# A change to a kernel

A Trainium2 kernel in raw Bass for eight cores. Each change is traced through the code before it is run; then its result is given, and at the end why.

## The inputs

From the reference program:

~~~python
kernel_name = 'mk_recurrent_d1_jaxref_1024_2ee045'
def setup_inputs(seed: int = 0):
    np.random.seed(seed)
    _w = jnp.asarray
    def _L0_attn_setup():
        import jax, jax.numpy as jnp
        import numpy as np
        import math
        H = 16
        N_EMBD = 1024
        EPS = 1e-05
        key = jax.random.key(seed)
        ks = jax.random.split(key, 6)
        B, T, C = (2, 2048, 1024)
        x = jax.random.normal(ks[0], (B, T, C), dtype=jnp.float32)
        s = 0.02
        Wq = jax.random.normal(ks[1], (C, N_EMBD), dtype=jnp.float32) * s
        Wk = jax.random.normal(ks[2], (C, N_EMBD), dtype=jnp.float32) * s
        Wv = jax.random.normal(ks[3], (C, N_EMBD), dtype=jnp.float32) * s
        Wo = jax.random.normal(ks[4], (N_EMBD, C), dtype=jnp.float32) * s
        return {'x': x, 'Wq': Wq, 'bq': jnp.zeros((N_EMBD,), jnp.float32), 'Wk': Wk, 'bk': jnp.zeros((N_EMBD,), jnp.float32), 'Wv': Wv, 'bv': jnp.zeros((N_EMBD,), jnp.float32), 'Wo': Wo, 'bo': jnp.zeros((C,), jnp.float32), 'gamma': jnp.ones((C,), jnp.float32), 'beta': jnp.zeros((C,), jnp.float32)}
    _L0_attn_in = _L0_attn_setup()
    def _L0_ffn_setup():
        import jax, jax.numpy as jnp
        import numpy as np
        DIM = 1024
        HIDDEN = 3072
        SCALE = 1.0 / 127.0
        def _dequant(w_int, dtype):
            return w_int.astype(dtype) * jnp.asarray(SCALE, dtype)
        key = jax.random.key(seed)
        k_x, k_g, k_u, k_d = jax.random.split(key, 4)
        x = jax.random.normal(k_x, (4, 2048, DIM), dtype=jnp.float32)
        w_gate = jax.random.randint(k_g, (HIDDEN, DIM), -127, 128, dtype=jnp.int32)
        w_up = jax.random.randint(k_u, (HIDDEN, DIM), -127, 128, dtype=jnp.int32)
        w_down = jax.random.randint(k_d, (DIM, HIDDEN), -127, 128, dtype=jnp.int32)
        return {'x': x, 'w_gate': w_gate, 'w_up': w_up, 'w_down': w_down}
    _L0_ffn_in = _L0_ffn_setup()
    _d = {
        "L0_attn_x": _L0_attn_in["x"],
        "L0_attn_Wq": _L0_attn_in["Wq"],
        "L0_attn_bq": _L0_attn_in["bq"],
        "L0_attn_Wk": _L0_attn_in["Wk"],
        "L0_attn_bk": _L0_attn_in["bk"],
        "L0_attn_Wv": _L0_attn_in["Wv"],
        "L0_attn_bv": _L0_attn_in["bv"],
        "L0_attn_Wo": _L0_attn_in["Wo"],
        "L0_attn_bo": _L0_attn_in["bo"],
        "L0_attn_gamma": _L0_attn_in["gamma"],
        "L0_attn_beta": _L0_attn_in["beta"],
        "L0_ffn_w_gate": _L0_ffn_in["w_gate"],
        "L0_ffn_w_up": _L0_ffn_in["w_up"],
        "L0_ffn_w_down": _L0_ffn_in["w_down"],
    }
    _x0 = _d["L0_attn_x"]
    _d["L0_attn_x"] = jax.random.normal(jax.random.fold_in(jax.random.key(seed), 1), (16, 2048, 1024), dtype=_x0.dtype)
    del _x0
    return _d
~~~

## The kernel

This version passes the check below. Parts that the changes do not touch are left out, as marked.

~~~python
import numpy as np
import ml_dtypes
from contextlib import ExitStack
import concourse.bass as bass
import concourse.mybir as mybir
from concourse.bass_utils import run_bass_kernel_spmd
F32 = mybir.dt.float32
BF16 = mybir.dt.bfloat16
I32 = mybir.dt.int32
AF = mybir.ActivationFunctionType
AL = mybir.AluOpType
AX = mybir.AxisListType
NB = 2
T = 2048
D = 1024
HID = 3072
NHC = 24
NHG = 8
def A(t, off, dims):
    return bass.AP(t, off, [list(d) for d in dims])
def build_program():
    nc = bass.Bass("TRN2", target_bir_lowering=False)
    x_in = nc.dram_tensor("x", [NB, T, D], F32, kind="ExternalInput")
# ... lines 24 to 31 stand in the diff
    heads_in = nc.dram_tensor("heads", [128, 128], BF16, kind="ExternalInput")
    pick_in = nc.dram_tensor("pick", [128, 2], F32, kind="ExternalInput")
    idf_in = nc.dram_tensor("identf", [128, 128], F32, kind="ExternalInput")
    y_out = nc.dram_tensor("y", [NB, T, D], F32, kind="ExternalOutput")
    scr_gu = nc.dram_tensor("scr_gu", [NHC, 128, 2048], BF16)
    scr_wd = nc.dram_tensor("scr_wd", [NHC // 2, 128, 2048], BF16)
    scr_wo = nc.dram_tensor("scr_wo", [2, 128, 8, D], BF16)
    scr_o = nc.dram_tensor("scr_o", [2, NB, D, T], BF16)
    ctx = ExitStack()
    def SB(n, s, d):
        return ctx.enter_context(nc.sbuf_tensor(n, s, d))
    def PS(n, s, d):
        return ctx.enter_context(nc.psum_tensor(n, s, d))
    def sem(n):
        return ctx.enter_context(nc.semaphore(n))
    MEM = SB("mem", [128, 204 * 256], F32)
    tri_s = SB("tri_s", [128, 128], F32)
    idf_s = SB("idf_s", [128, 128], F32)
    one_f = SB("one_f", [128, 128], F32)
# ... lines 51 to 57 stand in the diff
        o = int(kb * 256)
        return MEM[:, o:o + n]
    def b16(kb, n):
        o = int(kb * 256)
        return MEM[:, o:o + n // 2].bitcast(BF16)
    XN = b16(0, 16 * T)
    xn4 = XN.rearrange("p (h dc t) -> p h dc t", h=2, dc=8)
    def xn(part, dc, lo, n):
        o = (part * 8 + dc) * T + lo
        return XN[:, o:o + n]
    xt = [f32(128 + 4 * i, 1024) for i in range(3)]
    xnt = [f32(140 + 4 * i, 1024) for i in range(2)]
    st6 = [tiny[:, 0:12], tiny[:, 12:24]]
    mv = [tiny[:, 24:26], tiny[:, 26:28]]
    lnv = [tiny[:, 28:29], tiny[:, 29:30]]
    rs = [tiny[:, 30:31], tiny[:, 31:32]]
# ... lines 74 to 93 stand in the diff
    PK = tiny[:, 54:56]
    NEGM = [tiny[:, 56:58], tiny[:, 58:60]]
    AVB, SUMB, PJ = pb[4], pb[5], [pb[6], pb[7]]
# ... lines 97 to 102 left out
    vecs = [gamb, betb, bob]
# ... lines 104 to 114 left out
    wgu = [b16(184, 2048), b16(188, 2048), b16(152, 2048), b16(156, 2048)]
    wdt = [b16(192, 2048), b16(196, 2048)]
    ld_const = sem("ld_const")
    v_const = sem("v_const")
    ld_x = [sem("ld_x%d" % i) for i in range(3)]
    v_bn = sem("v_bn")
    v_mv = sem("v_mv")
    a_ln = sem("a_ln")
    a_rs = sem("a_rs")
    v_xn = sem("v_xn")
# ... lines 125 to 138 stand in the diff
    t_n = sem("t_n")
    v_rd = sem("v_rd")
    v_x = sem("v_x")
    t_x = sem("t_x")
# ... lines 143 to 149 stand in the diff
    t_av = sem("t_av")
    a_fl = sem("a_fl")
# ... lines 152 to 158 stand in the diff
    ld_ot = [sem("ld_ot0"), sem("ld_ot1")]
    t_op = sem("t_op")
    v_oe = sem("v_oe")
# ... lines 162 to 181 left out
    STEPS = [(qb, a) for qb in range(4) for a in range(0, 4 * qb + 4, 2)]
    ND = len(STEPS)
    PER_B = ND * NHG
    def tiles(d):
        qb, a = STEPS[d]
        out = []
        for st in (a, a + 1):
            lo = max(qb * 512, st * 128)
            for hh in range(2):
                out.append((st, hh, lo, qb * 512 + 512 - lo))
        return out
    def diag(d):
        qb, a = STEPS[d]
        return a >= 4 * qb
    def fill(pair, b, first):
# ... lines 197 to 210 left out
        for gi, g in enumerate(groups):
            total = 48 if g[0] == "v" else 24
            cost = 0.5 if g[0] == "v" else 1.0
            for m in range(total):
                seq.append((cost, ("F", g, m, m + 1, m + 1 == total)))
                if m == total // 2 and 1 <= gi <= 8:
                    seq.append((0, ("N", pair, gi - 1)))
                if m == total // 2 and gi == 9:
                    seq.append((0, ("X", pair)))
            if gi == 3 and pair + 1 < NHG:
                seq.append((0, ("W", "k", pair + 1, 0)))
            if gi == 7:
                if pair + 1 < NHG:
                    seq.append((0, ("W", "q", pair + 1, 0)))
        if len(groups) == 8:
            seq += [(1e-3, ("N", pair, 7)), (1e-3, ("X", pair))]
        return seq
    def joined(events):
        out = []
        for e in events:
            if e[0] == "F" and out and out[-1][0] == "F" and out[-1][1] == e[1] and out[-1][3] == e[2]:
                out[-1] = ("F", e[1], out[-1][2], e[3], e[4])
            else:
                out.append(e)
        return out
    def attention_order(b):
# ... lines 237 to 242 stand in the diff
        def flush():
# ... lines 244 to 254 stand in the diff
                seq = [(0, ("W", "o", k, 0))] + seq
            mm = [s for s in seq if s[0] != 1e-3]
            tail = [s[1] for s in seq if s[0] == 1e-3]
# ... lines 258 to 269 stand in the diff
                    spent += mm[at][0]
                    part.append(mm[at][1])
                    at += 1
                for e in joined(part):
# ... lines 274 to 287 stand in the diff
    NW = [len(w) for w in WITEMS]
    def w_source(e):
        if e[1] == "o":
            return A(wo_in, e[2] * D, [[8 * D, 128], [1, D]])
        if e[1] == "v":
            return A(wv_in, (e[2] * 2 + e[3]) * 131072, [[1024, 128], [1, 1024]])
        return A(wqk_in, ({"q": 0, "k": 1}[e[1]] * NHG + e[2]) * 131072, [[1024, 128], [1, 1024]])
    kq_done, v_done = [], []
    g = 0
    for b in range(NB):
        at = {}
        for e in ORDER[b]:
            if e[0] == "F" and e[4]:
                g += 1
                at[e[1]] = g
        kq_done.append([at[("q", k, 3)] for k in range(NHG)])
        v_done.append([at[("v", k // 2, 7)] for k in range(NHG)])
    LASTD = [max(d for d in range(ND) if STEPS[d][0] == qb) for qb in range(4)]
    DIAGS = sum(diag(d) for d in range(ND))
    def mk_done(J):
        return 4 * (J // ND * DIAGS + sum(diag(d) for d in range(J % ND)))
    with nc.Block() as block:
        @block.sync
        def _(e):
            for dst, src in ((tri_s, tri_in), (heads_s, heads_in), (pick_s, pick_in),
                             (idf_s, idf_in), (bqk_s, bqk_in)):
                e.dma_start(out=dst[:, :], in_=src[:, :]).then_inc(ld_const, 16)
            iw = 0
            for b in range(NB):
                if b:
                    e.wait_ge(v_o2, b * 16)
# ... lines 319 to 325 stand in the diff
                    if tt >= 3:
                        e.wait_ge(v_xn, n - 2)
                    e.dma_start(out=xt[n % 3], in_=A(x_in, (b * T + tt * 128) * D,
# ... lines 329 to 335 stand in the diff
                        if nload == 4:
                            break
                for tt in range(tt + 1, 16):
                    n = b * 16 + tt
                    e.wait_ge(v_xn, n - 2)
                    e.dma_start(out=xt[n % 3], in_=A(x_in, (b * T + tt * 128) * D,
                                                     [[D, 128], [1, D]])).then_inc(ld_x[n % 3], 16)
                q = b * 32
                wo_n = 0
                for ev in ORDER[b]:
# ... lines 346 to 357 stand in the diff
                    if ev[0] == "E2":
                        k, qb = ev[1], ev[2]
# ... lines 360 to 366 stand in the diff
                e.wait_ge(st_o[0], (b + 1) * 16 * 32)
                e.wait_ge(st_o[1], (b + 1) * 16 * 32)
                e.wait_ge(t_av, (b + 1) * PER_B)
                e.wait_ge(st_wo, 8 * 32)
                for i in range(3):
                    e.dma_start(out=vecs[i], in_=A(vec_in, i * D, [[0, 128], [1, D]])).then_inc(ld_vec, 16)
                for p in range(2):
                    e.dma_start(out=wosl[p], in_=A(scr_wo, p * D * D,
                                                   [[8 * D, 128], [1, 8 * D]])).then_inc(ld_wo, 16)
                for tt in range(16):
# ... lines 377 to 379 left out
                    for p in range(2):
                        e.dma_start(out=ofm[p][s].rearrange("p (dc j) -> p dc j", dc=8),
                                    in_=A(scr_o, (p * NB + b) * D * T + tt * 128,
                                          [[T, 128], [128 * T, 8], [1, 128]])).then_inc(ld_ot[s], 16)
                e.wait_ge(v_s, (b + 1) * 16)
                if b == 0:
                    e.wait_ge(cast_w, 16 * 9)
                for tb in range(8):
                    for hc in range(NHC):
# ... lines 389 to 392 left out
                        e.dma_start(out=wgu[s], in_=A(scr_gu, hc * 128 * 2048,
                                                      [[2048, 128], [1, 2048]])).then_inc(ld_gu[s], 16)
                    for h2 in range(NHC // 2):
# ... lines 396 to 399 left out
                        elif n >= 2:
                            e.wait_ge(t_dl, (b * 8 + tb) * 4)
                        e.dma_start(out=wdt[s], in_=A(scr_wd, h2 * 128 * 2048,
                                                      [[2048, 128], [1, 2048]])).then_inc(ld_wd[s], 16)
                    for s in range(2):
                        tt = tb * 2 + s
                        n = b * 16 + tt
                        if n >= 2:
                            e.wait_ge(v_o2, n - 1)
                        e.dma_start(out=xt2[s], in_=A(x_in, (b * T + tt * 128) * D,
# ... lines 410 to 466 stand in the diff
            e.wait_ge(v_const, 4)
            r = 0
            nn = 0
            J = 0
            q = 0
            iw = 0
            need_rd = [0, 0]
            need_neg = [0, 0]
            w_at = {"k": 0, "q": 0, "v": 0, "o": 0}
            for b in range(NB):
                for tt in range(16):
                    n = b * 16 + tt
                    e.wait_ge(v_xn, n + 1)
                    for g in range(2):
# ... lines 481 to 485 left out
                        for j in range(4):
                            dc = g * 4 + j
                            ins = e.transpose(pb[m % 6][:, j * 128:(j + 1) * 128],
# ... lines 489 to 491 left out
                for ev in ORDER[b]:
                    if ev[0] == "W":
                        iw += 1
                        w_at[ev[1]] = iw
                    elif ev[0] == "F":
# ... lines 497 to 505 stand in the diff
                            half, mm = divmod(m, 24)
                            wp, xp = ((0, 0), (0, 1), (1, 0))[mm // 8]
                            dc = mm % 8
                            if kind == "v":
                                ins = e.matmul(bank[:, half * 256:half * 256 + 256],
                                               xn(xp, dc, (2 * i + half) * 128, 128),
                                               WS["v"][wp][:, dc * 256:dc * 256 + 256],
                                               start=(mm == 0), stop=(mm == 23))
                            else:
                                ins = e.matmul(bank[:, 0:512], WS[kind][wp][:, dc * 128:dc * 128 + 128],
                                               xn(xp, dc, i * 512, 512), start=(mm == 0), stop=(mm == 23))
                        if last:
                            ins.then_inc(t_pj, 1)
                            r += 1
# ... lines 520 to 525 stand in the diff
                        need_rd[x] = nn
# ... lines 527 to 533 stand in the diff
                        need_neg[x] = nx
                    elif ev[0] == "S":
                        _, k, d = ev
                        (K0, K1), (Q0, Q1) = KQ[k % 2]
                        if d == 0:
                            e.wait_ge(v_pl, kq_done[b][k])
                        for t0 in (0, 2):
                            if J:
                                e.wait_ge(a_ex, 4 * (J - 1) + t0 + 2)
                            for i, (kx, qx) in enumerate(((K0, Q0), (K0, Q1), (K1, Q0))):
                                for t in (t0, t0 + 1):
                                    st, hh, lo, N = tiles(d)[t]
                                    rr = slice(hh * 64, hh * 64 + 64)
                                    ins = e.matmul(pb[t][:, 0:N], kx[rr, st * 128:st * 128 + 128],
                                                   qx[rr, lo:lo + N], start=(i == 0), stop=(i == 2),
                                                   tile_position=(hh * 64, 0))
                                    if i == 2:
                                        ins.then_inc(t_sc, 1)
                        J += 1
                    elif ev[0] == "AV":
                        _, k, d = ev
                        ja = b * PER_B + k * ND + d
                        qb, a = STEPS[d]
                        Vh, Vl = V[(k // 2) % 2]
                        last = d + 1 == ND or STEPS[d + 1][0] != qb
                        if a == 0:
# ... lines 560 to 562 left out
                            e.wait_ge(v_pl, v_done[b][k])
                        for t0 in (0, 2):
                            e.wait_ge(v_pp, 4 * ja + t0 + 2)
                            for i in range(5):
                                for t in (t0, t0 + 1):
                                    st, hh, lo, N = tiles(d)[t]
# ... lines 569 to 578 left out
                        ins.then_inc(t_av, 1)
# ... lines 580 to 599 left out
                for tb in range(8):
                    t0 = tb * 256
                    for hc in range(NHC):
# ... lines 603 to 605 left out
                        for gu in range(2):
# ... lines 607 to 613 left out
                            for xp in range(2):
                                for dc in range(8):
                                    ins = e.matmul(pb[2 * gu + s][:, 0:256],
                                                   wgu[n % 4][:, (gu * 8 + dc) * 128:(gu * 8 + dc + 1) * 128],
                                                   xn(xp, dc, t0, 256), start=(xp == 0 and dc == 0),
# ... lines 619 to 623 left out
                    for hc in range(NHC):
# ... lines 625 to 628 left out
                        for t2 in range(2):
                            for oh in range(2):
                                for p in range(2):
                                    ins = e.matmul(pb[t2 * 2 + oh][:, 0:512],
# ... lines 633 to 641 left out
        def _(e):
            e.wait_ge(v_const, 4)
            J = 0
# ... lines 645 to 650 stand in the diff
                        n = b * 16 + i
                        e.wait_ge(v_mv, n + 1)
                        if n >= 2:
                            e.wait_ge(v_xn, n - 1)
                        e.activation(lnv[n % 2], mv[n % 2][:, 1:2], AF.Ln, bias=EPS).then_inc(a_ln, 1)
                        e.wait_ge(a_ln, n + 1)
                        e.activation(rs[n % 2], lnv[n % 2], AF.Exp, scale=-0.5).then_inc(a_rs, 1)
                    if i >= 2:
                        tt = i - 2
                        for g in range(2):
                            m = tt * 2 + g
                            e.wait_ge(t_tr, b * 32 + m + 1)
                            e.activation(xn4[:, 0, g * 4:g * 4 + 4, tt * 128:(tt + 1) * 128],
# ... lines 664 to 702 stand in the diff
                        e.wait_ge(t_av, b * PER_B + ev[1] * ND + LASTD[ev[2]] + 1)
                        if q:
# ... lines 705 to 709 left out
                        e.activation(LI[q % 2], LN, AF.Exp, scale=-1.0).then_inc(a_li, 1)
                        q += 1
                    elif ev[0] == "E2":
                        n = b * 32 + ev[1] * 4 + ev[2]
# ... lines 714 to 720 stand in the diff
                    if b or tt:
                        e.wait_ge(a_sqc, b * 16 + tt)
                    e.activation(sqc, s_tile(tt), AF.Square,
# ... lines 724 to 727 left out
                e.activation(rc16, rc16, AF.Exp, scale=-0.5).then_inc(a_rsc, 1)
                e.wait_ge(v_s, (b + 1) * 16)
                e.wait_ge(t_op, (b + 1) * 32)
                for tb in range(8):
                    for hc in range(NHC):
# ... lines 733 to 737 left out
                        e.activation(sil[s], pb[s][:, 0:256], AF.Silu, scale=1.0 / 127.0).then_inc(a_sil, 1)
# ... lines 739 to 741 left out
                        e.activation(hact[0][:, hc * 256:(hc + 1) * 256], hfl[s], AF.Copy).then_inc(a_hh, 1)
                    for t2 in range(2):
                        tt = tb * 2 + t2
                        n = b * 16 + tt
                        for h in range(2):
# ... lines 747 to 749 left out
                            e.activation(gt[:, h * 512:(h + 1) * 512], pb[t2 * 2 + h][:, 0:512], AF.Silu,
                                         scale=1.0 / 127.0).then_inc(a_g, 1)
                        e.wait_ge(v_o2, n + 1)
                        e.dma_start(out=A(y_out, (b * T + tt * 128) * D, [[D, 128], [1, D]]),
# ... lines 754 to 757 left out
        def _(e):
# ... lines 759 to 761 left out
            e.memset(NEGM[0], 0.0).then_inc(v_const, 1)
            e.wait_ge(ld_const, 80)
            J = 0
# ... lines 765 to 770 stand in the diff
                    if i < 16:
                        n = b * 16 + i
                        e.wait_ge(ld_x[n % 3], 16 * (n // 3 + 1))
                        for g in range(2):
                            if n >= 2:
                                e.wait_ge(v_mv, n - 1)
                            e.bn_stats(st6[n % 2][:, 6 * g:6 * g + 6],
                                       xt[n % 3][:, g * 512:(g + 1) * 512]).then_inc(v_bn, 1)
# ... lines 779 to 782 left out
                    if 1 <= i <= 16:
# ... lines 784 to 787 left out
                        e.tensor_scalar(xnt[n % 2], xt[n % 3], mv[n % 2][:, 0:1], rs[n % 2],
                                        AL.subtract, AL.mult).then_inc(v_xn, 1)
                    if i >= 2:
                        tt = i - 2
                        for g in range(2):
                            m = tt * 2 + g
                            e.wait_ge(a_hi, b * 32 + m + 1)
# ... lines 795 to 826 stand in the diff
                        x = (r - 1) % 2
                        e.wait_ge(t_n, nn + 1)
                        nx = b * NHG + pair
                        if i == 0 and nx:
                            e.wait_ge(v_x, 4 * nx)
                        e.reduce_max(KM[0][:, i:i + 1], PJ[x][:, 0:512], axis=AX.X).then_inc(v_rd, 1)
                        nn += 1
                        if i == 7:
                            e.wait_ge(v_rd, nn)
                            if nx:
                                e.wait_ge(t_x, nx)
                            e.reduce_max(MX, KM[0].rearrange("p (w c) -> p w c", w=2), axis=AX.X).then_inc(v_x, 1)
# ... lines 839 to 845 stand in the diff
                        nx = b * NHG + ev[1]
                        x = (r - 1) % 2
                        e.wait_ge(t_x, nx + 1)
                        if nx >= 2:
                            e.wait_ge(a_ex, 4 * ND * (nx - 1))
# ... lines 851 to 879 stand in the diff
                    e.wait_ge(t_op, b * 32 + n + 1)
                    e.tensor_add(s_tile(tt)[:, oh * 512:(oh + 1) * 512], pb[n % 4][:, 0:512],
                                 bob[:, oh * 512:(oh + 1) * 512]).then_inc(v_oe, 1)
                e.wait_ge(v_oe, 32 * (b + 1))
                for tt in range(16):
                    e.reduce_sum(suc[:, tt:tt + 1], s_tile(tt), axis=AX.X).then_inc(v_sumc, 1)
# ... lines 886 to 891 left out
                e.scalar_tensor_tensor(m2c, ssqc, 1.0 / 1024.0, m2c, AL.mult, AL.subtract).then_inc(v_stc, 1)
# ... lines 893 to 895 left out
                for tt in range(16):
                    a = s_tile(tt)
                    e.tensor_scalar(a, a, negmuc[:, tt:tt + 1], rc16[:, tt:tt + 1],
                                    AL.add, AL.mult).then_inc(v_n2, 1)
# ... lines 900 to 904 left out
                for tb in range(8):
                    for hc in range(NHC):
# ... lines 907 to 913 left out
                        e.scalar_tensor_tensor(hfl[s], pb[2 + s][:, 0:256], 1.0 / 127.0, sil[s],
                                               AL.mult, AL.mult).then_inc(v_h, 1)
# ... lines 916 to 936 left out
def kernel(L0_attn_x, L0_attn_Wq, L0_attn_bq, L0_attn_Wk, L0_attn_bk,
           L0_attn_Wv, L0_attn_bv, L0_attn_Wo, L0_attn_bo,
           L0_attn_gamma, L0_attn_beta,
           L0_ffn_w_gate, L0_ffn_w_up, L0_ffn_w_down):
    f32 = np.float32
    x = np.ascontiguousarray(np.asarray(L0_attn_x, dtype=f32))
    tri = np.triu(np.ones((128, 128), dtype=f32))
    heads = np.zeros((128, 128), dtype=f32)
    heads[0:64, 0:64] = 1.0
    heads[64:128, 64:128] = 1.0
    pick = np.zeros((128, 2), dtype=f32)
    pick[0, 0] = 1.0
    pick[64, 1] = 1.0
    def by_pair(w):
        return np.asarray(w, dtype=f32).reshape(8, 128, NHG, 128).transpose(2, 1, 0, 3)
    wqk = np.ascontiguousarray(np.stack([by_pair(w) for w in (L0_attn_Wq, L0_attn_Wk)]))
# ... lines 953 to 962 stand in the diff
    wgu = np.ascontiguousarray(np.stack([by_chunk(L0_ffn_w_gate), by_chunk(L0_ffn_w_up)], axis=2)
# ... lines 964 to 970 stand in the diff
        m = dict(base)
        m["x"] = np.ascontiguousarray(x[2 * c:2 * c + 2])
        in_maps.append(m)
    nc = _get_nc()
    res = run_bass_kernel_spmd(nc, in_maps, core_ids=list(range(8)))
    out = np.concatenate([r["y"].reshape(2, T, D) for r in res.results], axis=0)
    return out.astype(np.float32)
~~~

## The check

Each version is built for the chip and then run in the instruction-level simulator with its race detector on. The run must end, and the outputs must be finite and agree with the reference within bounds. A version can fail by a data race, a semaphore race, a deadlock, NaN or inf, wrong values, a read of memory that it has not written, or a refusal by the build. The simulator fills memory that was never written with NaN and refuses most reads of bytes that still belong to an earlier tile.

## Change 1, to the kernel above

~~~diff
--- before.py
+++ after.py
@@ -24,8 +24,8 @@
     wqk_in = nc.dram_tensor("wqk", [2, NHG, 128, 8, 128], F32, kind="ExternalInput")
     wv_in = nc.dram_tensor("wv", [NHG // 2, 2, 128, 4, 256], F32, kind="ExternalInput")
     wo_in = nc.dram_tensor("wo", [128, 8, D], F32, kind="ExternalInput")
-    bqk_in = nc.dram_tensor("bqk", [128, 16], F32, kind="ExternalInput")
-    vec_in = nc.dram_tensor("vecs", [4, D], F32, kind="ExternalInput")
+    bqk_in = nc.dram_tensor("bqkv", [128, 24], F32, kind="ExternalInput")
+    vec_in = nc.dram_tensor("vecs", [3, D], F32, kind="ExternalInput")
     wgu_in = nc.dram_tensor("wgu", [NHC, 128, 2 * 8 * 128], I32, kind="ExternalInput")
     wd_in = nc.dram_tensor("wd", [NHC // 2, 128, 2 * D], I32, kind="ExternalInput")
     tri_in = nc.dram_tensor("tri", [128, 128], F32, kind="ExternalInput")
@@ -51,7 +51,7 @@
     heads_s = SB("heads_s", [128, 128], BF16)
     one_b = SB("one_b", [128, 64], BF16)
     pick_s = SB("pick_s", [128, 2], F32)
-    bqk_s = SB("bqk_s", [128, 16], F32)
+    bqk_s = SB("bqk_s", [128, 24], F32)
     tiny = SB("tiny", [128, 64], F32)
     pb = [PS("pb%d" % i, [128, 512], F32) for i in range(8)]
     def f32(kb, n):
@@ -74,20 +74,18 @@
     EPS = tiny[:, 32:33]
     KQ = [[[b16(64 + 16 * s + 8 * w + 4 * p, T) for p in range(2)] for w in range(2)] for s in range(2)]
     V = [[b16(96 + 16 * s + 8 * p, 4096) for p in range(2)] for s in range(2)]
-    PT = [f32(128 + 2 * i, 512) for i in range(4)]
+    PT = [[f32(128 + 2 * i, 512) for i in range(4)], [f32(kb, 512) for kb in (176, 178, 196, 198)]]
     PH = [[b16(136 + 4 * s + i, 512) for i in range(4)] for s in range(2)]
     PL = [[b16(144 + 4 * s + i, 512) for i in range(4)] for s in range(2)]
     WS = {"k": [b16(152, 1024), b16(154, 1024)], "q": [b16(156, 1024), b16(158, 1024)],
           "v": [b16(160, 2048), b16(164, 2048)], "o": [b16(200, 1024), b16(202, 1024)]}
     WST = [f32(168, 1024), f32(172, 1024)]
-    EV = [f32(176, 512), f32(178, 512)]
     SQ = [b16(180, 512), b16(181, 512)]
     LN = f32(182, 512)
     LI = [f32(184, 512), f32(186, 512)]
     O32 = [f32(188, 512), f32(190, 512)]
     OH = [b16(192, 512), b16(193, 512)]
     OL = [b16(194, 512), b16(195, 512)]
-    BV = f32(196, 1024)
     KM = [tiny[:, 34:42], tiny[:, 42:50]]
     MX = tiny[:, 50:52]
     COL = tiny[:, 52:53]
@@ -125,14 +123,12 @@
     t_tr = sem("t_tr")
     a_hi = sem("a_hi")
     v_lo = sem("v_lo")
-    ld_bv = sem("ld_bv")
     cast_w = sem("cast_w")
     ld_w = [sem("ld_w0"), sem("ld_w1")]
-    p_wh = sem("p_wh")
-    p_w = sem("p_w")
+    a_wh = sem("a_wh")
+    v_w = sem("v_w")
     st_wo = sem("st_wo")
     t_pj = sem("t_pj")
-    v_pe = sem("v_pe")
     a_sq = sem("a_sq")
     a_ev = sem("a_ev")
     v_pl = sem("v_pl")
@@ -143,7 +139,7 @@
     v_neg = sem("v_neg")
     t_sc = sem("t_sc")
     a_ex = sem("a_ex")
-    p_mk = sem("p_mk")
+    v_mk = sem("v_mk")
     a_ph = sem("a_ph")
     v_ph = sem("v_ph")
     v_pp = sem("v_pp")
@@ -152,7 +148,7 @@
     a_li = sem("a_li")
     v_ml = sem("v_ml")
     a_oh = sem("a_oh")
-    p_ol = sem("p_ol")
+    v_ol = sem("v_ol")
     st_o = [sem("st_o0"), sem("st_o1")]
     ld_vec = sem("ld_vec")
     ld_wo = sem("ld_wo")
@@ -237,6 +233,8 @@
         ev = []
         late = []
         def put(e):
+            if e[0] == "F" and e[4]:
+                flush()
             ev.append(e)
             if e[0] == "F" and e[4]:
                 late.append(("G", e[1]))
@@ -244,11 +242,12 @@
             ev.extend(late)
             late.clear()
         for e in joined([e for _, e in fill(0, b, True)]):
-            if e[0] == "F" and e[4] and len(late):
+            if e[0] == "N":
                 flush()
             put(e)
         flush()
         ev.append(("S", 0, 0))
+        ends = []
         for k in range(NHG):
             seq = fill(k + 1, b, False) if k + 1 < NHG else []
             if b == 0:
@@ -258,12 +257,13 @@
             total = sum(c for c, _ in mm)
             at = 0
             spent = 0.0
-            last = ND - 4
+            last = ND - 5 if tail else ND - 4
             for d in range(ND):
                 j = k * ND + d + 1
                 if j < PER_B:
                     ev.append(("S", j // ND, j % ND))
-                    flush()
+                ev.extend(ends)
+                ends.clear()
                 part = []
                 goal = total * (d + 1) / (last + 1)
                 while at < len(mm) and (spent < goal - 1e-9 or d >= last):
@@ -274,14 +274,14 @@
                     if e[0] == "N":
                         flush()
                     put(e)
-                if tail and d >= ND - 3:
-                    flush()
+                flush()
+                if tail and d in (ND - 4, ND - 2):
                     ev.append(tail.pop(0))
                 ev.append(("AV", k, d))
                 if d + 1 == ND or STEPS[d + 1][0] != STEPS[d][0]:
                     ev.append(("E", k, STEPS[d][0]))
-                    late.append(("E2", k, STEPS[d][0]))
-        flush()
+                    ends.append(("E2", k, STEPS[d][0]))
+        ev.extend(ends)
         return ev
     ORDER = [attention_order(b) for b in range(NB)]
     WITEMS = [[e for e in ORDER[b] if e[0] == "W"] for b in range(NB)]
@@ -319,7 +319,6 @@
                     e.wait_ge(t_dl, b * 32)
                     e.wait_ge(st_y[0], 128 * b)
                     e.wait_ge(st_y[1], 128 * b)
-                e.dma_start(out=BV, in_=A(vec_in, 3 * D, [[0, 128], [1, D]])).then_inc(ld_bv, 16)
                 nload = 0
                 for tt in range(16):
                     n = b * 16 + tt
@@ -329,7 +328,7 @@
                                                      [[D, 128], [1, D]])).then_inc(ld_x[n % 3], 16)
                     if tt >= 2 and nload < 6:
                         if iw >= 2:
-                            e.wait_ge(p_w, iw - 1)
+                            e.wait_ge(v_w, iw - 1)
                         e.dma_start(out=WST[iw % 2], in_=w_source(WITEMS[b][nload])).then_inc(ld_w[iw % 2], 16)
                         iw += 1
                         nload += 1
@@ -346,12 +345,12 @@
                     if ev[0] == "W":
                         ahead = 2 + WITEMS[b].index(ev)
                     if ev[0] == "W" and nload < NW[b] and nload <= ahead:
-                        e.wait_ge(p_w, iw - 1)
+                        e.wait_ge(v_w, iw - 1)
                         e.dma_start(out=WST[iw % 2], in_=w_source(WITEMS[b][nload])).then_inc(ld_w[iw % 2], 16)
                         iw += 1
                         nload += 1
                     if ev[0] == "W" and ev[1] == "o":
-                        e.wait_ge(p_w, sum(NW[:b]) + WITEMS[b].index(ev) + 1)
+                        e.wait_ge(v_w, sum(NW[:b]) + WITEMS[b].index(ev) + 1)
                         for p in range(2):
                             e.dma_start(out=A(scr_wo, p * D * D + ev[2] * D, [[8 * D, 128], [1, D]]),
                                         in_=WS["o"][p]).then_inc(st_wo, 16)
@@ -360,7 +359,7 @@
                         e.wait_ge(a_oh, q + 1)
                         e.dma_start(out=A(scr_o, (b * D + k * 128) * T + qb * 512, [[T, 128], [1, 512]]),
                                     in_=OH[q % 2]).then_inc(st_o[q % 2], 16)
-                        e.wait_ge(p_ol, q + 1)
+                        e.wait_ge(v_ol, q + 1)
                         e.dma_start(out=A(scr_o, ((NB + b) * D + k * 128) * T + qb * 512, [[T, 128], [1, 512]]),
                                     in_=OL[q % 2]).then_inc(st_o[q % 2], 16)
                         q += 1
@@ -410,57 +409,20 @@
                                                       [[D, 128], [1, D]])).then_inc(ld_x2[s], 16)
         @block.gpsimd
         def _(e):
-            iw = 0
-            q = 0
-            J = 0
-            mk = 0
-            wo_n = 0
             ncast = 0
-            pj = 0
-            e.wait_ge(ld_const, 80)
-            for b in range(NB):
-                for ev in ORDER[b]:
-                    if ev[0] == "W":
-                        hi, lo = WS[ev[1]]
-                        if ev[1] == "v":
-                            hi, lo = [t[:, ev[3] * 1024:ev[3] * 1024 + 1024] for t in (hi, lo)]
-                        e.wait_ge(ld_w[iw % 2], 16 * (iw // 2 + 1))
-                        if ev[1] == "o":
-                            e.wait_ge(st_wo, 32 * wo_n)
-                            wo_n += 1
-                        else:
-                            e.wait_ge(t_pj, pj)
-                        e.tensor_copy(hi, WST[iw % 2]).then_inc(p_wh, 1)
-                        e.wait_ge(p_wh, iw + 1)
-                        e.tensor_sub(lo, WST[iw % 2], hi).then_inc(p_w, 1)
-                        iw += 1
-                    elif ev[0] == "F" and ev[4]:
-                        pj += 1
-                    elif ev[0] == "S":
-                        d = ev[2]
-                        if diag(d):
-                            for t in range(4):
-                                e.wait_ge(a_ex, 4 * J + t + 1)
-                                e.tensor_tensor(PT[t][:, 0:128], PT[t][:, 0:128], tri_s[:, :],
-                                                AL.mult).then_inc(p_mk, 1)
-                        if b == 0 and d == 4 and ncast < 9:
-                            for _ in range(2 if ncast < 8 else 1):
-                                i = ncast
-                                if i < 6:
-                                    e.dma_start(out=A(scr_gu, i * 4 * 262144, [[2048, 512], [1, 2048]]),
-                                                in_=A(wgu_in, i * 4 * 262144, [[2048, 512], [1, 2048]])).then_inc(cast_w, 16)
-                                else:
-                                    i -= 6
-                                    e.dma_start(out=A(scr_wd, i * 4 * 262144, [[2048, 512], [1, 2048]]),
-                                                in_=A(wd_in, i * 4 * 262144, [[2048, 512], [1, 2048]])).then_inc(cast_w, 16)
-                                ncast += 1
-                        J += 1
-                    elif ev[0] == "E2":
-                        e.wait_ge(a_oh, q + 1)
-                        if q >= 2:
-                            e.wait_ge(st_o[q % 2], 32 * (q // 2))
-                        e.tensor_sub(OL[q % 2], O32[q % 2], OH[q % 2]).then_inc(p_ol, 1)
-                        q += 1
+            for ev in ORDER[0]:
+                if ev[0] == "S" and ev[2] == 4:
+                    e.wait_ge(a_ex, 4 * (ev[1] * ND + ev[2]) + 4)
+                    for _ in range(2 if ncast < 8 else 1):
+                        i = ncast
+                        if i < 6:
+                            e.dma_start(out=A(scr_gu, i * 4 * 262144, [[2048, 512], [1, 2048]]),
+                                        in_=A(wgu_in, i * 4 * 262144, [[2048, 512], [1, 2048]])).then_inc(cast_w, 16)
+                        elif i < 9:
+                            i -= 6
+                            e.dma_start(out=A(scr_wd, i * 4 * 262144, [[2048, 512], [1, 2048]]),
+                                        in_=A(wd_in, i * 4 * 262144, [[2048, 512], [1, 2048]])).then_inc(cast_w, 16)
+                        ncast += 1
         @block.tensor
         def _(e):
             e.wait_ge(ld_const, 80)
@@ -497,9 +459,10 @@
                         _, (kind, idx, i), m0, m1, last = ev
                         bank = PJ[r % 2]
                         if m0 == 0:
-                            e.wait_ge(p_w, w_at[kind])
+                            e.wait_ge(v_w, w_at[kind])
                             if r >= 2:
-                                e.wait_ge(v_pe, r - 1)
+                                e.wait_ge(a_ev, r - 1)
+                                e.wait_ge(v_pl, r - 1)
                             e.wait_ge(v_rd, need_rd[r % 2])
                             e.wait_ge(v_neg, need_neg[r % 2])
                         for m in range(m0, m1):
@@ -520,6 +483,8 @@
                     elif ev[0] == "N":
                         x = (r - 1) % 2
                         e.wait_ge(a_sq, nn + 1)
+                        e.wait_ge(a_ev, r)
+                        e.wait_ge(v_pl, r)
                         e.matmul(PJ[x][:, 0:512], heads_s[:, :], SQ[nn % 2],
                                  start=True, stop=True).then_inc(t_n, 1)
                         nn += 1
@@ -527,7 +492,8 @@
                     elif ev[0] == "X":
                         x = (r - 1) % 2
                         e.wait_ge(v_rd, nn)
-                        e.wait_ge(v_pe, r)
+                        e.wait_ge(a_ev, r)
+                        e.wait_ge(v_pl, r)
                         nx = b * NHG + ev[1] + 1
                         e.wait_ge(v_x, 4 * nx)
                         e.matmul(PJ[x][:, 0:2], one_f[:, :], PK, start=True, stop=True).then_inc(t_x, 1)
@@ -645,6 +611,9 @@
             q = 0
             r = 0
             nn = 0
+            iw = 0
+            wo_n = 0
+            e.wait_ge(ld_const, 80)
             for b in range(NB):
                 for i in range(18):
                     if i < 16:
@@ -664,39 +633,55 @@
                                          pb[m % 6][:, 0:512].rearrange("p (dc j) -> p dc j", dc=4),
                                          AF.Copy).then_inc(a_hi, 1)
                 for ev in ORDER[b]:
-                    if ev[0] == "F" and ev[4]:
+                    if ev[0] == "W":
+                        hi = WS[ev[1]][0]
+                        if ev[1] == "v":
+                            hi = hi[:, ev[3] * 1024:ev[3] * 1024 + 1024]
+                        e.wait_ge(ld_w[iw % 2], 16 * (iw // 2 + 1))
+                        if ev[1] == "o":
+                            e.wait_ge(st_wo, 32 * wo_n)
+                            wo_n += 1
+                        else:
+                            e.wait_ge(t_pj, r)
+                        e.activation(hi, WST[iw % 2], AF.Copy).then_inc(a_wh, 1)
+                        iw += 1
+                    elif ev[0] == "F" and ev[4]:
                         kind, idx, i = ev[1]
-                        e.wait_ge(v_pe, r + 1)
+                        e.wait_ge(t_pj, r + 1)
                         if kind == "v":
-                            dst = V[idx % 2][0][:, i * 512:(i + 1) * 512]
+                            e.activation(V[idx % 2][0][:, i * 512:(i + 1) * 512], PJ[r % 2][:, 0:512],
+                                         AF.Copy).then_inc(a_ev, 1)
                         else:
-                            dst = KQ[idx % 2]["kq".index(kind)][0][:, i * 512:(i + 1) * 512]
+                            c = (8 if kind == "k" else 0) + idx
+                            e.activation(KQ[idx % 2]["kq".index(kind)][0][:, i * 512:(i + 1) * 512],
+                                         PJ[r % 2][:, 0:512], AF.Identity,
+                                         bias=bqk_s[:, c:c + 1]).then_inc(a_ev, 1)
                             if nn >= 2:
                                 e.wait_ge(t_n, nn - 1)
-                            e.activation(SQ[nn % 2], EV[r % 2], AF.Square).then_inc(a_sq, 1)
+                            e.activation(SQ[nn % 2], PJ[r % 2][:, 0:512], AF.Square,
+                                         bias=bqk_s[:, c:c + 1]).then_inc(a_sq, 1)
                             nn += 1
-                        e.activation(dst, EV[r % 2], AF.Copy).then_inc(a_ev, 1)
                         r += 1
                     elif ev[0] == "S":
                         _, k, d = ev
                         if d == 0:
                             e.wait_ge(v_neg, b * NHG + k + 1)
+                        if J >= 2:
+                            e.wait_ge(t_av, J - 1)
+                            e.wait_ge(v_pp, 4 * (J - 1))
                         for t in range(4):
                             st, hh, lo, N = tiles(d)[t]
                             e.wait_ge(t_sc, 4 * J + t + 1)
-                            if J:
-                                e.wait_ge(v_pp, 4 * (J - 1) + t + 1)
-                            e.activation(PT[t][:, 0:N], pb[t][:, 0:N], AF.Exp,
-                                         bias=NEGM[k % 2][:, hh:hh + 1]).then_inc(a_ex, 1)
-                            if t % 2:
-                                N0 = tiles(d)[t - 1][3]
+                            e.activation(PT[J % 2][t][:, 0:N], pb[t][:, 0:N], AF.Exp,
+                                         bias=NEGM[k % 2][:, hh:hh + 1], scale=0.125).then_inc(a_ex, 1)
+                            if t >= 2:
+                                t1 = 2 * (t - 2)
+                                N1 = tiles(d)[t1][3]
                                 if diag(d):
-                                    e.wait_ge(p_mk, mk_done(J) + t)
+                                    e.wait_ge(v_mk, mk_done(J) + t1 + 1)
                                 else:
-                                    e.wait_ge(a_ex, 4 * J + t)
-                                if J >= 2:
-                                    e.wait_ge(t_av, J - 1)
-                                e.activation(PH[J % 2][t - 1][:, 0:N0], PT[t - 1][:, 0:N0],
+                                    e.wait_ge(a_ex, 4 * J + t1 + 1)
+                                e.activation(PH[J % 2][t1][:, 0:N1], PT[J % 2][t1][:, 0:N1],
                                              AF.Copy).then_inc(a_ph, 1)
                         J += 1
                     elif ev[0] == "E":
@@ -714,7 +699,8 @@
                         e.wait_ge(v_ml, n + 1)
                         if n >= 2:
                             e.wait_ge(st_o[n % 2], 32 * (n // 2))
-                        e.activation(OH[n % 2], O32[n % 2], AF.Copy).then_inc(a_oh, 1)
+                        e.activation(OH[n % 2], O32[n % 2], AF.Identity,
+                                     bias=bqk_s[:, 16 + ev[1]:17 + ev[1]]).then_inc(a_oh, 1)
                 e.wait_ge(ld_vec, 48 * (b + 1))
                 for tt in range(16):
                     e.wait_ge(v_oe, b * 32 + 2 * tt + 2)
@@ -765,6 +751,8 @@
             q = 0
             r = 0
             rl = 0
+            iw = 0
+            qo = 0
             nn = 0
             for b in range(NB):
                 for i in range(18):
@@ -795,32 +783,27 @@
                             e.tensor_sub(xn4[:, 1, g * 4:g * 4 + 4, tt * 128:(tt + 1) * 128],
                                          pb[m % 6][:, 0:512].rearrange("p (dc j) -> p dc j", dc=4),
                                          xn4[:, 0, g * 4:g * 4 + 4, tt * 128:(tt + 1) * 128]).then_inc(v_lo, 1)
-                e.wait_ge(ld_bv, 16 * (b + 1))
                 for ev in ORDER[b]:
-                    if ev[0] == "F" and ev[4]:
-                        kind, idx, i = ev[1]
-                        e.wait_ge(t_pj, r + 1)
-                        if r >= 2:
-                            e.wait_ge(a_ev, r - 1)
-                            e.wait_ge(v_pl, r - 1)
-                        if kind == "v":
-                            bv = BV[:, idx * 256:idx * 256 + 256].unsqueeze(1).broadcast_to([128, 2, 256])
-                            e.tensor_tensor(EV[r % 2].rearrange("p (h j) -> p h j", h=2),
-                                            PJ[r % 2][:, 0:512].rearrange("p (h j) -> p h j", h=2),
-                                            bv, AL.add).then_inc(v_pe, 1)
-                        else:
-                            c = (8 if kind == "k" else 0) + idx
-                            e.tensor_scalar(EV[r % 2], PJ[r % 2][:, 0:512], bqk_s[:, c:c + 1],
-                                            0.5 if kind == "k" else 0.25, AL.add, AL.mult).then_inc(v_pe, 1)
+                    if ev[0] == "W":
+                        hi, lo = WS[ev[1]]
+                        if ev[1] == "v":
+                            hi, lo = [t[:, ev[3] * 1024:ev[3] * 1024 + 1024] for t in (hi, lo)]
+                        e.wait_ge(a_wh, iw + 1)
+                        e.tensor_sub(lo, WST[iw % 2], hi).then_inc(v_w, 1)
+                        iw += 1
+                    elif ev[0] == "F" and ev[4]:
                         r += 1
                     elif ev[0] == "G":
                         kind, idx, i = ev[1]
+                        e.wait_ge(a_ev, rl + 1)
                         if kind == "v":
                             hi, lo = [V[idx % 2][p][:, i * 512:(i + 1) * 512] for p in range(2)]
+                            e.tensor_sub(lo, PJ[rl % 2][:, 0:512], hi).then_inc(v_pl, 1)
                         else:
+                            c = (8 if kind == "k" else 0) + idx
                             hi, lo = [KQ[idx % 2]["kq".index(kind)][p][:, i * 512:(i + 1) * 512] for p in range(2)]
-                        e.wait_ge(a_ev, rl + 1)
-                        e.tensor_sub(lo, EV[rl % 2], hi).then_inc(v_pl, 1)
+                            e.scalar_tensor_tensor(lo, PJ[rl % 2][:, 0:512], bqk_s[:, c:c + 1], hi,
+                                                   AL.add, AL.subtract).then_inc(v_pl, 1)
                         rl += 1
                     elif ev[0] == "N":
                         _, pair, i = ev
@@ -839,7 +822,7 @@
                             e.wait_ge(v_x, 4 * nx + 1)
                             e.tensor_add(COL, MX[:, 0:1], MX[:, 1:2]).then_inc(v_x, 1)
                             e.wait_ge(v_x, 4 * nx + 2)
-                            e.tensor_scalar(COL, COL, -0.505, -0.01, AL.mult, AL.add).then_inc(v_x, 1)
+                            e.tensor_scalar(COL, COL, -0.505 / 8.0, -0.01, AL.mult, AL.add).then_inc(v_x, 1)
                             e.wait_ge(v_x, 4 * nx + 3)
                             e.tensor_scalar(PK, pick_s[:, :], COL, None, AL.mult).then_inc(v_x, 1)
                     elif ev[0] == "X":
@@ -851,29 +834,40 @@
                         e.tensor_copy(NEGM[ev[1] % 2], PJ[x][:, 0:2]).then_inc(v_neg, 1)
                     elif ev[0] == "S":
                         d = ev[2]
-                        for t in range(4):
-                            if t % 2 == 0:
-                                t1 = t + 1
-                                N1 = tiles(d)[t1][3]
-                                if diag(d):
-                                    e.wait_ge(p_mk, mk_done(J) + t1 + 1)
-                                e.wait_ge(a_ex, 4 * J + t1 + 1)
-                                if J >= 2:
-                                    e.wait_ge(t_av, J - 1)
-                                e.tensor_copy(PH[J % 2][t1][:, 0:N1], PT[t1][:, 0:N1]).then_inc(v_ph, 1)
-                                e.wait_ge(a_ph, 2 * J + t // 2 + 1)
-                            else:
-                                e.wait_ge(v_ph, 2 * J + t // 2 + 1)
+                        for t0 in (0, 2):
+                            if diag(d):
+                                for t in (t0, t0 + 1):
+                                    e.wait_ge(a_ex, 4 * J + t + 1)
+                                    e.tensor_tensor(PT[J % 2][t][:, 0:128], PT[J % 2][t][:, 0:128], tri_s[:, :],
+                                                    AL.mult).then_inc(v_mk, 1)
+                                e.wait_ge(v_mk, mk_done(J) + t0 + 2)
+                            t = t0 + 1
                             N = tiles(d)[t][3]
-                            e.tensor_sub(PL[J % 2][t][:, 0:N], PT[t][:, 0:N],
+                            e.wait_ge(a_ex, 4 * J + t + 1)
+                            if J >= 2 and t0 == 0:
+                                e.wait_ge(t_av, J - 1)
+                            e.tensor_copy(PH[J % 2][t][:, 0:N], PT[J % 2][t][:, 0:N]).then_inc(v_ph, 1)
+                            e.wait_ge(v_ph, 2 * J + t0 // 2 + 1)
+                            e.tensor_sub(PL[J % 2][t][:, 0:N], PT[J % 2][t][:, 0:N],
+                                         PH[J % 2][t][:, 0:N]).then_inc(v_pp, 1)
+                            t = t0
+                            e.wait_ge(a_ph, 2 * J + t0 // 2 + 1)
+                            e.tensor_sub(PL[J % 2][t][:, 0:N], PT[J % 2][t][:, 0:N],
                                          PH[J % 2][t][:, 0:N]).then_inc(v_pp, 1)
                         J += 1
                     elif ev[0] == "E":
                         e.wait_ge(a_li, q + 1)
                         if q >= 2:
-                            e.wait_ge(p_ol, q - 1)
+                            e.wait_ge(v_ol, q - 1)
                         e.tensor_mul(O32[q % 2], AVB[:, 0:512], LI[q % 2]).then_inc(v_ml, 1)
                         q += 1
+                    elif ev[0] == "E2":
+                        e.wait_ge(a_oh, qo + 1)
+                        if qo >= 2:
+                            e.wait_ge(st_o[qo % 2], 32 * (qo // 2))
+                        e.scalar_tensor_tensor(OL[qo % 2], O32[qo % 2], bqk_s[:, 16 + ev[1]:17 + ev[1]], OH[qo % 2],
+                                               AL.add, AL.subtract).then_inc(v_ol, 1)
+                        qo += 1
                 e.wait_ge(ld_vec, 48 * (b + 1))
                 for n in range(32):
                     tt, oh = n // 2, n % 2
@@ -953,10 +947,10 @@
     wv = np.asarray(L0_attn_Wv, dtype=f32).reshape(2, 4, 128, NHG // 2, 256).transpose(3, 0, 2, 1, 4)
     wv = np.ascontiguousarray(wv)
     wo = np.ascontiguousarray(np.asarray(L0_attn_Wo, dtype=f32).reshape(8, 128, D).transpose(1, 0, 2))
-    bqk = np.ascontiguousarray(np.concatenate(
-        [np.asarray(v, dtype=f32).reshape(8, 128).T for v in (L0_attn_bq, L0_attn_bk)], axis=1))
+    bqkv = np.ascontiguousarray(np.concatenate(
+        [np.asarray(v, dtype=f32).reshape(8, 128).T for v in (L0_attn_bq, L0_attn_bk, L0_attn_bv)], axis=1))
     vecs = np.ascontiguousarray(np.stack(
-        [np.asarray(v, dtype=f32) for v in (L0_attn_gamma, L0_attn_beta, L0_attn_bo, L0_attn_bv)]))
+        [np.asarray(v, dtype=f32) for v in (L0_attn_gamma, L0_attn_beta, L0_attn_bo)]))
     def by_chunk(w):
         w = np.asarray(w, dtype=np.int32).reshape(NHC, 128, 8, 128)
         return w.transpose(0, 3, 2, 1)
@@ -964,7 +958,7 @@
                                ).reshape(NHC, 128, 2048)
     wd = np.asarray(L0_ffn_w_down, dtype=np.int32).T.reshape(NHC // 2, 2, 128, D)
     wd = np.ascontiguousarray(wd.transpose(0, 2, 1, 3)).reshape(NHC // 2, 128, 2 * D)
-    base = dict(wqk=wqk, wv=wv, wo=wo, bqk=bqk, vecs=vecs, wgu=wgu, wd=wd, tri=tri,
+    base = dict(wqk=wqk, wv=wv, wo=wo, bqkv=bqkv, vecs=vecs, wgu=wgu, wd=wd, tri=tri,
                 heads=heads.astype(ml_dtypes.bfloat16), pick=pick, identf=np.eye(128, dtype=f32))
     in_maps = []
     for c in range(8):
~~~

### Trace

1. Hunks in order.
- `bqk_s` grows to [128, 24], fed by `bqkv`; `vecs` loses its fourth row.
- `PT` becomes two sets: KB 128–135, and KB 176, 178, 196, 198. `EV` and `BV` go.
- Semaphores: `ld_bv`, `v_pe` go; `p_wh`, `p_w`, `p_mk`, `p_ol` become `a_wh`, `v_w`, `v_mk`, `v_ol`.
- `attention_order`: `put` flushes before a finished "F"; E2 goes through `ends`, placed after the next "S"; tail and flush placement change.
- sync: BV load gone, waits renamed.
- gpsimd: only the cast DMAs remain.
- tensor: projection waits on `a_ev` and `v_pl`; N and X too.
- scalar: weight hi copy, evacuation with bias, SQ from PSUM, Exp with scale 0.125, PH for t=0 delayed.
- vector: weight lo, `G` from PSUM, masks, E2 low part.
- host: packing.

2. Space. PT set 1 takes KB 176–179 (old EV) and 196–199 (old BV, 4 KiB). No printed SBUF name in the attention phase overlaps them: SQ 180, LN 182, OL 194–195, WS "o" 200–203. `wgu`, `wdt` reuse 184–199 later. `wdt[1]` is KB 196–199, loaded in the feed-forward part; sync first passes `t_av >= (b+1)*PER_B` and `v_s`. The PT set 1 readers are the mask products, the PL subtractions and PH copies, which precede `v_pp`, which precedes the last AV. Closed.
For b=1, set 1 is rewritten after feed-forward of b=0: Exp waits `t_sc`, far behind x loads gated by `v_o2` and `t_dl`; `t_dl >= b*32` covers wdt readers. Closed.

3. Constants. `ld_const` has five loads, 80. Scalar adds `wait_ge(ld_const, 80)`, as it now reads `bqk_s` biases. gpsimd no longer reads tri. Column 16+k is bv for pair k, features k*128 + p: O32 partitions hold the pair's 128 features as stored at `(b*D + k*128)*T`. Softmax rows sum to one, so adding bv after normalisation is equal. Good.

4. Scaling. Before, k was times 0.5 and q times 0.25, product 0.125. Now Exp applies `scale=0.125` to raw scores; the bias is added after the scale. Bound: earlier MX from sums of squares of 0.5k and 0.25q; COL = -0.505*(a+b) with k²/4 + q²/16. Now k² + q² times -0.505/8. Bound q·k/8 ≤ (q²+k²)/16 = 0.0625 sum; 0.505/8 = 0.063. Valid bound. Is it too loose? With x normalised and weights 0.02, k entries have deviation 0.64; |k|² ≈ 26 mean, max about 55; sum 110 times 0.063 = 6.9. Old: 0.505*(13.75+3.4)=8.7. No underflow. SQ in bf16 gives relative error 2^-9, covered by the 1% slack roughly; exp has range anyway.

5. Event order by hand, first projection group. `put(F last)`: flush emits older G, then F, then late=[G]. So at most one G pending, and it precedes the next final F. Opening list: `N` triggers flush. N(pair,i) is placed in the middle of group i+1. In the middle of group gi, N(gi-1): joined events: F(g1, 0..13), N(0), F(g1 rest, last). At N: flush emits G(g0), then N. At N, r on PE = 1, x=(r-1)%2 = 0: bank of group 0. PE waits `a_sq >= 1`, `a_ev >= 1`, `v_pl >= 1`. Scalar does group 0 evacuation at its F event: waits `t_pj >= 1`. Vector does G(g0) before N, waiting `a_ev >= 1`. PE meanwhile writes bank 1. No cycle.

6. PE rule on reuse. Group r at bank r%2 waits `a_ev >= r-1` and `v_pl >= r-1`: group r-2 done. G for group r-2 in vector order: emitted before final F of group r-1. Vector reaches it after earlier vector events. Can vector stand at something needing PE past group r start? Vector events before G(r-2) in the list: attention S events, needing a_ex and a_ph for preceding S, available as PE issued those scores earlier in the list. Flush in the loop now sits before AV, after the part. Vector S event for J+1 precedes G in list; PE's S(J+1) comes earlier than the part. Fine.
But a_sq: scalar's SQ reads `PJ[r%2]` after a_ev increments. Nothing in the quoted group-start waits names `a_sq`. For kq groups, N waits `a_sq` at x bank and then writes PJ[x], and `need_rd` covers N's reader. Group r+2 in the same bank follows N(r) in PE order? N(gi-1) lies in the middle of gi, before group gi+1. Group gi+1 reuses bank of gi-1. So `a_sq` is met first in PE order. For v groups, no SQ. The final kq group's N (pair,7) comes mid-gi 8 or in the tail. In tail case X also reuses the bank. Closed.

7. PSUM collisions between scalar and vector in the projection bank. Scalar does a_ev (Identity from PJ), then SQ from the same PJ. Vector's G waits `a_ev >= rl+1` only, then reads `PJ[rl%2]` by `scalar_tensor_tensor`. Scalar's SQ activation issues right after the a_ev one and reads the same bank, same quadrants. The PSUM page of the Trainium skill states that two reads by ScalarE and VectorE of one bank and quadrant at once raise `PSUM_COLLISION`. Question: does anything order G after SQ for k and q groups? Vector list: ... F final, later G, then N. G waits only `a_ev`. N waits `t_n`, after G. In G's branch no `a_sq` wait is printed; the whole branch is shown in the hunk. Semaphore `a_sq` is counted by PE N only, and N waits `v_pl >= r`, so it lies after G.

8. Test of timing for group 0. Scalar: Identity over 512 finishes, `a_ev`=1; before SQ(nn=0) no `t_n` wait. SQ starts on scalar straight after. Vector, idle at G(g0) with `a_ev >= 1`, starts `scalar_tensor_tensor` on PJ[0] at the same moment. Both read bank pb[6]. Is vector at G by then? Its list: W lo copies, F (no work), G; PE needs `v_w` for the first W event only, and scalar's hi copies for the others come before its evacuation. So likely yes: the overlap is not only possible but usual. Both are reads; whether the race detector counts a bank conflict of reads is the remaining question; the check names PSUM bank conflicts among data races. Before the change, scalar read EV in SBUF, so this pair is new.

9. SBUF hazards, weights. Vector W waits `a_wh >= iw+1`, writes lo; earlier readers of lo are matmuls, ordered because scalar waited `t_pj >= r` before hi. For "o", scalar waited `st_wo`. WST reload waits `v_w`, implying scalar's read done. Scalar stage: `t_pj >= r` where r counts finished F in list order; PE proceeds. Closed.

10. PT/PH. Scalar Exp at J waits `v_pp >= 4(J-1)`, `t_av >= J-1`, so set J%2 of J-2 is free; scalar's own PH copies are before `v_pp` of their tile. The PH[0] copy at t=2 waits `v_mk >= mk_done+1`; vector mask 0 waits `a_ex` 4J+1. PH[2] at t=3 waits `v_mk` +3; vector reaches it after PL of tile 0, needing `a_ph` 2J+1, issued at t=2. No cycle: `a_ex` 4J+2 comes at t=1. The PL write order for tile 2: t0=2, `a_ph >= 2J+2`. Count 2 per J. PE scores wait `a_ex` 4(J-1)+t0+2, before rewriting pb[t]. Closed.

11. E, E2. E on vector precedes E2 by `ends`, placed after next S; `v_ol >= q-1` at the second following E: E2 for q-2 is emitted before. Scalar E2: `st_o >= 32*(n//2)`, sync stores hi after `a_oh`, lo after `v_ol`. Sync's E2 order agrees. Last `ends` extends at the end. Cast count: 8 pairs give 2 each up to `ncast` 8, then one; nine heads are not reached, k=0..7: 2,2,2,2 then 1 for k=4 makes nine; for k=5 to 7 `ncast`=9,10,11, and `2 if ncast < 8 else 1` with `elif i < 9` skips. Fine.

12. Operands. `scalar_tensor_tensor` takes one PSUM tensor, an SBUF [P,1] scalar and an SBUF tensor: legal. The output `lo` starts at partition 0. Correct.

13. Weighing. The values agree, waits form no cycle found, space fits. The open fault is the read-read meeting of the SQ activation with G's `scalar_tensor_tensor` in one projection bank, with no semaphore between. It recurs at other k and q groups too. A detector that looks only at pairs containing a write would let it by. The forecast is a data race as a PSUM bank conflict, with a pass as the alternative if reads are not counted.

Verdict before the run: it fails with a data race (chance of passing: 42 in 100).

### Result

The version deadlocked.

~~~text
DeadlockException: Deadlock detected!
simulate(): machine quiescent with 5 timeline(s) still parked — deadlock:
  Core 0: DVE waits for SP, SP waits for DVE.
  Core 0: DVE is stuck at I-49067 (EventSemaphore, just before kernel.py:765): ld_x2 (Sem104) is 16 and must be >= 32. SP I-63 (DMACopy, kernel.py:327) would add 16, but comes 3 instructions after I-60, where SP is stuck; 8 more instructions would add to it.
  Core 0: SP is stuck at I-60 (EventSemaphore, just before kernel.py:332): v_w (Sem117) is 0 and must be >= 1. DVE I-49244 (TensorTensor, kernel.py:792) would add 1, but comes 177 instructions after I-49067, where DVE is stuck; 55 more instructions would add to it.
  Core 0: PL is stuck at I-1826 (EventSemaphore, just before kernel.py:419): a_ex (Sem129) is 0 and must be >= 20. ACT I-40760 (Activation, kernel.py:675) would add 1, but comes 173 instructions after I-40587, where ACT is stuck; 1279 more instructions would add to it.
  Core 0: ACT is stuck at I-40587 (EventSemaphore, just before kernel.py:624): v_mv (Sem106) is 5 and must be >= 6. DVE I-49074 (BNStatsAggregate, kernel.py:770) would add 1, but comes 7 instructions after I-49067, where DVE is stuck; 26 more instructions would add to it.
  Core 0: PE is stuck at I-1885 (EventSemaphore, just before kernel.py:450): v_xn (Sem109) is 4 and must be >= 5. DVE I-49077 (TensorScalarPtr, kernel.py:776) would add 1, but comes 10 instructions after I-49067, where DVE is stuck; 27 more instructions would add to it.
~~~

## Why change 1 failed

Another version passed the same check. Against the failing version:

~~~diff
--- before.py
+++ after.py
@@ -242,7 +242,7 @@
             ev.extend(late)
             late.clear()
         for e in joined([e for _, e in fill(0, b, True)]):
-            if e[0] == "N":
+            if e[0] in "NX":
                 flush()
             put(e)
         flush()
@@ -271,7 +271,7 @@
                     part.append(mm[at][1])
                     at += 1
                 for e in joined(part):
-                    if e[0] == "N":
+                    if e[0] in "NX":
                         flush()
                     put(e)
                 flush()
@@ -326,19 +326,10 @@
                         e.wait_ge(v_xn, n - 2)
                     e.dma_start(out=xt[n % 3], in_=A(x_in, (b * T + tt * 128) * D,
                                                      [[D, 128], [1, D]])).then_inc(ld_x[n % 3], 16)
-                    if tt >= 2 and nload < 6:
-                        if iw >= 2:
-                            e.wait_ge(v_w, iw - 1)
+                    if tt in (2, 3):
                         e.dma_start(out=WST[iw % 2], in_=w_source(WITEMS[b][nload])).then_inc(ld_w[iw % 2], 16)
                         iw += 1
                         nload += 1
-                        if nload == 4:
-                            break
-                for tt in range(tt + 1, 16):
-                    n = b * 16 + tt
-                    e.wait_ge(v_xn, n - 2)
-                    e.dma_start(out=xt[n % 3], in_=A(x_in, (b * T + tt * 128) * D,
-                                                     [[D, 128], [1, D]])).then_inc(ld_x[n % 3], 16)
                 q = b * 32
                 wo_n = 0
                 for ev in ORDER[b]:
@@ -753,6 +744,7 @@
             rl = 0
             iw = 0
             qo = 0
+            nk = 0
             nn = 0
             for b in range(NB):
                 for i in range(18):
@@ -802,6 +794,8 @@
                         else:
                             c = (8 if kind == "k" else 0) + idx
                             hi, lo = [KQ[idx % 2]["kq".index(kind)][p][:, i * 512:(i + 1) * 512] for p in range(2)]
+                            nk += 1
+                            e.wait_ge(a_sq, nk)
                             e.scalar_tensor_tensor(lo, PJ[rl % 2][:, 0:512], bqk_s[:, c:c + 1], hi,
                                                    AL.add, AL.subtract).then_inc(v_pl, 1)
                         rl += 1
~~~

The message reports a two-engine cycle, and it pins the pair. Sync's prologue still reads

`if tt >= 2 and nload < 6:` / `if iw >= 2:` / `e.wait_ge(v_w, iw - 1)`

The trips at tt=2 and tt=3 load both `WST` slots, so iw=2. At tt=4 x tile 4 is issued, then sync stops at `v_w >= 1` (I-60). Tile 5 lies behind that wait (I-63).

`v_w` is now raised only by vector, in `for ev in ORDER[b]`, after its 18-trip normalisation loop. In that loop vector reaches i=5 and needs `ld_x[2] >= 16 * (5 // 3 + 1)` = 32. Only tile 2 has arrived, so the value is 16. Scalar, tensor and gpsimd starve behind these two.

In the passing kernel gpsimd raised `p_w`. It had no such loop: ahead of its first `p_w` it waited only for `ld_const`, `ld_w`, `t_pj >= 0` and its own `p_wh`, so sync could go on.

Hunk 3 loads just the two free slots in the prologue (`tt in (2, 3)`) and leaves later loads to the W events. That is a cure.

The deciding rule comes from the code and the message: an engine's stream cannot pass its own wait. A chip would hang too, since the skill's hang page lists unsatisfiable semaphore waits as a cause.

The trace in hindsight. Step 1's "waits renamed" hid the fault, and no later step walked sync's prologue. Step 9 took the reload as safe because it "waits `v_w`", without asking when vector first raises it. The printed `if iw >= 2` at tt=4, set against vector's 18-trip loop before `ORDER[b]`, shows the cycle.

Steps 7 and 8 named a second hazard, and the repaired version adds `e.wait_ge(a_sq, nk)` in hunks 4 and 5. The skill's PSUM page says a ScalarE read with a VectorE read of one bank and quadrant raises the error. Vector stopped in its normalisation loop, before any `G`, so this run does not show whether the checker reports it. Step 8 is wrong that "the check names PSUM bank conflicts among data races": the check as printed lists only a data race and a semaphore race. Step 13 built its forecast on that claim, and its "waits form no cycle found" missed the cycle in the prologue.

Step 5 tested only "N" in the opening list. An "X" in mid-group 9 leaves group 8's "G" pending. Tensor then waits `v_pl >= r`, while vector, which must reach that "G", waits `t_x` first. This is likely another deadlock in the opening list (not run); hunks 1 and 2 flush before "X", in the opening list and in the loop. Step 6's claim that vector's earlier events all have what they need therefore fails there.

To carry over. When a semaphore's increments move to another engine, find everything that engine must finish before its first increment, and check that each waiter, prologue loops included, does not hold up the data for that work.
